# A change to a kernel

A Trainium2 kernel in Tile for eight cores. Each change is traced through the code before it is run; then its result is given, and at the end why.

## The inputs

From the reference program:

~~~python
kernel_name = 'mk_xattn_ffn_d2_seqx_r4_0787e5'
~~~

The reference program's inputs, by name, type and shape, before any split over the cores:

~~~text
x: bfloat16 [2, 1024, 256]
ctx_1024: bfloat16 [2, 77, 256]
L0_xattn_Wq: bfloat16 [256, 16, 64]
L0_xattn_Wk: bfloat16 [256, 16, 64]
L0_xattn_Wv: bfloat16 [256, 16, 64]
L0_xattn_scale_q: bfloat16 [64]
L0_xattn_scale_k: bfloat16 [64]
L0_xattn_Wo: bfloat16 [16, 64, 256]
L0_xattn_bo: bfloat16 [256]
L0_ffn_router_w: bfloat16 [256, 8]
L0_ffn_w_in: bfloat16 [8, 256, 256]
L0_ffn_b_in: bfloat16 [8, 256]
L0_ffn_w_out: bfloat16 [8, 256, 256]
L0_ffn_b_out: bfloat16 [8, 256]
L1_xattn_W: bfloat16 [256, 512]
L1_xattn_b: bfloat16 [256]
L1_ffn_router_w: bfloat16 [8, 256]
L1_ffn_router_b: bfloat16 [8]
L1_ffn_w1: bfloat16 [8, 1024, 256]
L1_ffn_b1: bfloat16 [8, 1024]
L1_ffn_w2: bfloat16 [8, 256, 1024]
L1_ffn_b2: bfloat16 [8, 256]
~~~

## The kernel

This version passes the check below.

~~~python
import concourse.bass as bass
import concourse.tile as tile
from concourse import mybir
BF = mybir.dt.bfloat16
F32 = mybir.dt.float32
ALU = mybir.AluOpType
ACT = mybir.ActivationFunctionType
AX = mybir.AxisListType
P = 128
NT = 2
TOK = 256
D = 256
NH = 16
DH = 64
NK = 77
E = 8
EPS_LN = 1e-5
EPS_RMS = 1e-6
GROUPS = [list(range(8))]
def input_shard_spec():
    all8 = ("core_a", "core_b", "hbm")
    return {
        "x": ("core_a", ("core_b", "hbm"), None),
        "ctx_1024": ("core_a", None, None),
        "L1_ffn_w1": (all8, None, None),
        "L1_ffn_w2": (all8, None, None),
    }
class Need:
    def __init__(self, *keys, on="pe", behind=None, slack=0.0, hold=0.0, guard=None, **res):
        self.keys, self.res, self.on = keys, res, on
        self.behind, self.slack, self.hold, self.guard = behind, slack, hold, guard
class Cost:
    def __init__(self, pe=0.0, act=0.0, dve=0.0, pool=0.0, lat=0.0, key=None, rel=None):
        self.pe, self.act, self.dve, self.pool, self.lat = pe, act, dve, pool, lat
        self.key, self.rel = key, rel or {}
class Sched:
    def __init__(self, res):
        self.streams, self.done = [], {}
        self.res = {k: [0.0] * n for k, n in res.items()}
        self.clk = dict(pe=0.0, act=0.0, dve=0.0, pool=0.0)
    def add(self, prio, gen, ready=0.0):
        self.streams.append([prio, len(self.streams), ready, gen, next(gen)])
    def ready(self, s):
        t = s[2]
        if s[4].guard and not s[4].guard():
            return None
        for k in s[4].keys:
            if k not in self.done:
                return None
            t = max(t, self.done[k])
        if s[4].behind:
            t = max(t, self.clk[s[4].behind] - s[4].slack)
        for r, n in s[4].res.items():
            free = sorted(self.res[r])
            if len(free) < n:
                return None
            t = max(t, free[n - 1])
        return t
    def run(self):
        while self.streams:
            cand = []
            for s in self.streams:
                r = self.ready(s)
                if r is not None:
                    cand.append([max(r, self.clk[s[4].on]), s[0], s[1], s])
            if not cand:
                assert all(s[4].guard for s in self.streams), [
                    (s[3].__name__, s[4].keys, s[4].res) for s in self.streams if not s[4].guard
                ]
                return
            for c in cand:
                if c[3][4].hold and c[1] >= 28:
                    for d in cand:
                        if d[1] < 20 and c[0] < d[0] < c[0] + c[3][4].hold:
                            c[0] = d[0] + 0.01
            now, _, _, s = min(cand, key=lambda c: c[:3])
            for r, n in s[4].res.items():
                self.res[r] = sorted(self.res[r])[n:]
            if s[4].on == "pe" and now > self.clk["pe"] + 0.4:
                self.awake(now - self.clk["pe"] - 0.3)
                self.clk["pe"] = now - 0.3
            c = next(s[3])
            t = now
            if c.pe:
                t = self.clk["pe"] = now + c.pe
                t += 0.1
            for e in ("act", "dve", "pool"):
                w = getattr(c, e)
                if w:
                    t = self.clk[e] = max(t, self.clk[e]) + w
                    t += 0.06
            t += c.lat
            for r, n in c.rel.items():
                self.res[r] += [t] * n
            if c.key is not None:
                self.done[c.key] = t
            s[2] = t
            try:
                s[4] = next(s[3])
            except StopIteration:
                self.streams.remove(s)
def kernel(tc, ins, outs):
    nc = tc.nc
    from contextlib import ExitStack
    with ExitStack() as ctx:
        const = ctx.enter_context(tc.tile_pool(name="const", bufs=1))
        work = ctx.enter_context(tc.tile_pool(name="work", bufs=2))
        small = ctx.enter_context(tc.tile_pool(name="small", bufs=4))
        hpool = ctx.enter_context(tc.tile_pool(name="hpool", bufs=4))
        psum = ctx.enter_context(
            tc.tile_pool(name="psum", bufs=7, space=bass.MemoryType.PSUM)
        )
        idle = ctx.enter_context(
            tc.tile_pool(name="idle", bufs=1, space=bass.MemoryType.PSUM)
        )
        def ps(shape, dt=F32):
            return psum.tile(shape, dt, tag="ps", name="ps")
        nc.scalar.preload_act_table_set("abs_reciprocal_sqrt_and_small")
        wake = const.tile([P, 2 * P], BF, name="wake")
        nc.vector.memset(wake[:], 0.0)
        ident = const.tile([P, P], BF, name="ident")
        nc.gpsimd.memset(ident[:], 1.0)
        nc.gpsimd.affine_select(
            out=ident[:], in_=ident[:], compare_op=ALU.is_equal, fill=0.0, base=0,
            pattern=[[-1, P]], channel_multiplier=1,
        )
        negh = const.tile([P, 1], F32, name="negh")
        nc.vector.memset(negh[:], -0.5)
        epsr = const.tile([P, 1], F32, name="epsr")
        nc.vector.memset(epsr[:], EPS_RMS)
        ones64 = const.tile([P, P], BF, name="ones64")
        nc.vector.memset(ones64[:], 0.0)
        nc.vector.memset(ones64[0:64, 0:64], 1.0)
        nc.vector.memset(ones64[64:128, 64:128], 1.0)
        inv128 = const.tile([P, P], BF, name="inv128")
        nc.vector.memset(inv128[:], 1.0 / 128)
        onesc = const.tile([P, 1], BF, name="onesc")
        nc.vector.memset(onesc[:], 1.0)
        kTb = const.tile([P, 8, 2, NK], BF, name="kTb")
        nc.vector.memset(kTb[:], 0.0)
        v1 = const.tile([NK, NH, DH + 1], BF, name="v1")
        nc.vector.memset(v1[:, :, DH:DH + 1], 1.0)
        def load_w(name, eng, view, shape):
            t = const.tile(shape, BF, name=name)
            eng.dma_start(out=t[:], in_=view)
            return t
        def qkv_view(name):
            return ins[name][:, :, :].rearrange("(p k) h e -> p k (h e)", k=2)
        wi_v = ins["L0_ffn_w_in"][:, :, :].rearrange("e (p k) h -> p e k h", k=2)
        wo_v = ins["L0_ffn_w_out"][:, :, :].rearrange("e (p m) d -> p e m d", m=2)
        xs = load_w("xs", nc.sync, ins["x"][0, :, :].rearrange("(t p) d -> p t d", p=P), [P, NT, D])
        cs = load_w("cs", nc.scalar, ins["ctx_1024"][0, :, :], [NK, D])
        sqk = const.tile([64, 2], BF, name="sqk")
        for i, nm in enumerate(("L0_xattn_scale_q", "L0_xattn_scale_k")):
            nc.scalar.dma_start(out=sqk[:, i:i + 1], in_=ins[nm][:].unsqueeze(1))
        wk = load_w("wk", nc.sync, qkv_view("L0_xattn_Wk"), [P, 2, 1024])
        wq = load_w("wq", nc.sync, qkv_view("L0_xattn_Wq"), [P, 2, 1024])
        wv = load_w("wv", nc.sync, qkv_view("L0_xattn_Wv"), [P, 2, 1024])
        w1n = load_w(
            "w1n", nc.sync,
            ins["L1_ffn_w1"][0, :, :].rearrange("(p j) d -> p j d", j=8), [P, 8, D],
        )
        w2n = load_w(
            "w2n", nc.sync,
            ins["L1_ffn_w2"][0, :, :].rearrange("(q p) h -> p q h", p=P), [P, 2, 1024],
        )
        wo = load_w(
            "wo", nc.sync,
            ins["L0_xattn_Wo"][:, :, :].rearrange("h e d -> (h e) d").rearrange("(c p) d -> p c d", p=P),
            [P, 8, D],
        )
        lw = load_w(
            "lw", nc.sync, ins["L1_xattn_W"][:, :].rearrange("(q p) d -> p q d", p=P), [P, 2, 512]
        )
        win, wout = [], []
        for q in range(2):
            win.append(load_w(f"win{q}", nc.sync, wi_v[:, 4 * q:4 * q + 4], [P, 4, 2, D]))
            wout.append(load_w(f"wout{q}", nc.sync, wo_v[:, 4 * q:4 * q + 4], [P, 4, 2, D]))
        sel = const.tile([P, 8, NK], BF, name="sel")
        xnT = const.tile([P, 2, TOK], BF, name="xnT")
        cT = const.tile([P, 2, NK], BF, name="cT")
        qnT = const.tile([P, 8, TOK], BF, name="qnT")
        mts = [[const.tile([P, P], BF, name=f"mt{t}{h}") for h in range(2)] for t in range(NT)]
        for t in range(NT):
            for h in range(2):
                nc.gpsimd.memset(mts[t][h][:], 0.0)
        mT = [const.tile([P, TOK], BF, name=f"mT{h}") for h in range(2)]
        PT = const.tile([NK, 8, 2, TOK], BF, name="PT")
        x1 = const.tile([P, NT, D], F32, name="x1")
        x1T = [const.tile([P, 2, P], BF, name=f"x1T{t}") for t in range(NT)]
        x2 = const.tile([P, NT, D], F32, name="x2")
        x2b = const.tile([P, NT, D], F32, name="x2b")
        x3 = const.tile([P, NT, D], F32, name="x3")
        x3T = const.tile([P, 2, TOK], BF, name="x3T")
        x4 = const.tile([P, NT, D], F32, name="x4")
        yb = [const.tile([P, D], BF, name=f"yb{t}") for t in range(NT)]
        binT = const.tile([P, 2, E], F32, name="binT")
        b1T = const.tile([P, 8, E], F32, name="b1T")
        rw1 = const.tile([P, 2, E], BF, name="rw1")
        lwT = const.tile([P, 4, D], BF, name="lwT")
        mb = const.tile([P, 2, P], BF, name="mb")
        sc = const.tile([P, 1], F32, name="sc")
        sc2 = const.tile([P, 2], F32, name="sc2")
        twice = const.tile([64, 2, 64], BF, name="twice")
        nc.vector.tensor_copy(out=twice[:], in_=ident[0:64, 0:64].unsqueeze(1).to_broadcast([64, 2, 64]))
        wsrc = [const.tile([P, 8, P], BF, name=f"wsrc{i}") for i in range(4)]
        wall = [const.tile([P, 8, 1024], BF, name=f"wall{i}") for i in range(4)]
        S = Sched(dict(ps=7, rms=3, h0=16, h1=6, h2=3))
        wps = idle.tile([P, 2 * P], F32, name="wps")
        def awake(us):
            for _ in range(int(us / 0.22)):
                nc.tensor.matmul(wps[:], lhsT=wake[:, 0:P], rhs=wake[:], start=True, stop=True)
        S.awake = awake
        for k, t in dict(
            x=2.3, ctx=2.5, wk=4.3, wq=5.9, sqk=5.9, wv=7.5, w1n=9.1, w2n=10.7, wo=12.6,
            lw=13.4, win0=17.0, win1=20.0, p0=26.0, p1=32.0, p2=38.0, p3=44.0,
        ).items():
            S.done[k] = t
        def layernorm(xin, keep=None):
            yield Need(on="dve", hold=0.35)
            st = small.tile([P, 6], F32, name="st")
            nc.vector.bn_stats(out=st[:], in_=xin)
            if keep is not None:
                nc.scalar.copy(out=keep, in_=xin)
            mv = small.tile([P, 2], F32, name="mv")
            nc.vector.bn_aggr(out=mv[:], in_=st[:])
            ve = small.tile([P, 1], F32, name="ve")
            nc.vector.tensor_scalar_add(out=ve[:], in0=mv[:, 1:2], scalar1=EPS_LN)
            rs = small.tile([P, 1], F32, name="rs")
            nc.gpsimd.tensor_tensor(out=rs[:], in0=ve[:], in1=negh[:], op=ALU.pow)
            yield Cost(dve=0.75, pool=0.6, lat=0.1)
            yield Need(on="dve", hold=0.35)
            xn = work.tile([P, D], BF, name="xn", bufs=3)
            nc.vector.tensor_scalar(
                out=xn[:], in0=xin, scalar1=mv[:, 0:1], scalar2=rs[:],
                op0=ALU.subtract, op1=ALU.mult,
            )
            yield Cost(dve=0.3)
            return xn
        def transpose_x(xn, dst, strided, key, rel=0):
            yield Need(ps=1)
            pt = ps([P, 2, P], BF)
            for k in range(2):
                src = xn[:].rearrange("p (a k) -> p k a", k=2)[:, k] if strided else xn[:, k * P:(k + 1) * P]
                nc.tensor.transpose(pt[:, k, :], src, ident[:])
            nc.vector.tensor_copy(out=dst, in_=pt[:])
            yield Cost(pe=0.12, dve=0.2, rel=dict(ps=1 + rel), key=key)
        small_in = {}
        def s_load():
            yield Need("xnT0", "xnT1", on="pool")
            bob = load_w("bob", nc.gpsimd, ins["L0_xattn_bo"][:].partition_broadcast(P), [P, D])
            rw0 = load_w(
                "rw0", nc.gpsimd,
                ins["L0_ffn_router_w"][:, :].rearrange("(p k) e -> p k e", k=2), [P, 2, E],
            )
            binr = load_w("binr", nc.gpsimd, ins["L0_ffn_b_in"][:, :], [E, D])
            bout = load_w("bout", nc.gpsimd, ins["L0_ffn_b_out"][:, :], [E, D])
            rw1r = load_w("rw1r", nc.gpsimd, ins["L1_ffn_router_w"][:, :], [E, D])
            b1r = load_w("b1r", nc.gpsimd, ins["L1_ffn_b1"][:, :], [E, 1024])
            b2r = load_w("b2r", nc.gpsimd, ins["L1_ffn_b2"][:, :], [E, D])
            lbb = load_w("lbb", nc.gpsimd, ins["L1_xattn_b"][:].partition_broadcast(P), [P, D])
            rb1 = load_w("rb1", nc.gpsimd, ins["L1_ffn_router_b"][:].partition_broadcast(P), [P, E])
            small_in.update(bob=bob, rw0=rw0, binr=binr, bout=bout, rw1r=rw1r, b1r=b1r, b2r=b2r, lbb=lbb, rb1=rb1)
            yield Cost(pool=9.0, lat=4.5, key="smalls")
        def s_x(t):
            yield Need("x", on="dve")
            yield Cost()
            xn = yield from layernorm(xs[:, t, :])
            yield from transpose_x(xn, xnT[:, :, t * P:(t + 1) * P], True, f"xnT{t}")
        def s_c():
            yield Need("ctx", ps=1)
            pt = ps([P, 2, 80], BF)
            for k in range(2):
                nc.tensor.transpose(
                    pt[:, k, 0:NK], cs[:].rearrange("n (a k) -> n k a", k=2)[:, k], ident[0:NK, 0:NK]
                )
            nc.vector.tensor_copy(out=cT[:], in_=pt[:, :, 0:NK])
            yield Cost(pe=0.12, dve=0.15, rel=dict(ps=1), key="cT")
            yield Need("smalls", ps=1)
            mp = ps([P, 2])
            for k in range(2):
                nc.tensor.matmul(
                    mp[:, k:k + 1], lhsT=cs[:, k * P:(k + 1) * P], rhs=onesc[0:NK, :], start=True, stop=True
                )
            nc.vector.tensor_scalar(
                out=mb[:], in0=mp[:].unsqueeze(2).to_broadcast([P, 2, P]), scalar1=1.0 / NK, scalar2=None,
                op0=ALU.mult,
            )
            yield Cost(pe=0.1, dve=0.4, rel=dict(ps=1), key="mb")
        def s_sel():
            yield Need("xnT0", "xnT1", on="dve")
            nc.vector.tensor_scalar(
                out=sel[:], in0=ident[:, 0:8].unsqueeze(2).to_broadcast([P, 8, NK]),
                scalar1=-1.0, scalar2=None, op0=ALU.mult,
            )
            yield Cost(dve=0.39, key="sel")
        def s_sc():
            yield Need("sqk", ps=1)
            pt = ps([P, 2])
            nc.tensor.matmul(pt[:], lhsT=twice[:].rearrange("p a e -> p (a e)"), rhs=sqk[:], start=True, stop=True)
            nc.vector.tensor_scalar(
                out=sc2[:], in0=pt[:], scalar1=0.3535533905932738, scalar2=None, op0=ALU.mult
            )
            nc.vector.tensor_tensor(out=sc[:], in0=sc2[:, 0:1], in1=sc2[:, 1:2], op=ALU.mult)
            yield Cost(pe=0.05, dve=0.3, rel=dict(ps=1), key="sc")
        def inv_rms(src, shape):
            n = shape[1] * shape[2]
            sq = work.tile(shape, BF, name="sq", bufs=3)
            nc.scalar.activation(out=sq[:], in_=src, func=ACT.Square)
            return sq
        def inv_rms2(sq, shape):
            sp = ps(shape)
            nc.tensor.matmul(sp[:], lhsT=ones64[:], rhs=sq[:], start=True, stop=True)
            rr = work.tile(shape, F32, name="rr", bufs=3)
            nc.scalar.activation(
                out=rr[:], in_=sp[:], func=ACT.Abs_reciprocal_sqrt, scale=1.0 / DH, bias=epsr[:]
            )
            return rr
        def s_q(t, g):
            tok = slice(t * P, (t + 1) * P)
            yield Need(f"xnT{t}", "wq", ps=2, rms=1)
            qp = ps([P, 4, P])
            for i in range(4):
                c = 4 * g + i
                for k in range(2):
                    nc.tensor.matmul(
                        qp[:, i, :], lhsT=wq[:, k, c * P:(c + 1) * P], rhs=xnT[:, k, tok],
                        start=(k == 0), stop=(k == 1),
                    )
            sq = inv_rms(qp[:], [P, 4, P])
            yield Cost(pe=0.5, act=0.5)
            yield Need()
            rr = inv_rms2(sq, [P, 4, P])
            nc.vector.tensor_tensor(out=qnT[:, 4 * g:4 * g + 4, tok], in0=qp[:], in1=rr[:], op=ALU.mult)
            if (t, g) == (1, 1):
                dummy = small.tile([1, 1], F32, name="dummy")
                nc.scalar.activation(out=dummy[:], in_=rr[0:1, 0, 0:1], func=ACT.Exp, scale=0.0)
                S.done["roots"] = 0.0
            yield Cost(pe=0.26, act=0.57 if (t, g) != (1, 1) else 1.9, dve=0.6, rel=dict(ps=2, rms=1), key=f"q{t}{g}")
        def s_k(b):
            yield Need("cT", "wk", ps=2, rms=1)
            kp = ps([P, 4, NK])
            for i in range(4):
                c = 4 * b + i
                for k in range(2):
                    nc.tensor.matmul(
                        kp[:, i, :], lhsT=wk[:, k, c * P:(c + 1) * P], rhs=cT[:, k, :],
                        start=(k == 0), stop=(k == 1),
                    )
            sq = inv_rms(kp[:], [P, 4, NK])
            yield Cost(pe=0.35, act=0.4)
            yield Need()
            rr = inv_rms2(sq, [P, 4, NK])
            yield Cost(pe=0.13, act=0.4)
            yield Need("sc", on="dve")
            for hh in range(2):
                pr = slice(hh * 64, hh * 64 + 64)
                nc.vector.scalar_tensor_tensor(
                    out=kTb[pr, 4 * b:4 * b + 4, hh, :], in0=kp[pr], scalar=sc[pr], in1=rr[pr],
                    op0=ALU.mult, op1=ALU.mult,
                )
            yield Cost(dve=0.9, rel=dict(ps=2, rms=1), key=f"k{b}")
        def s_v(b):
            yield Need("cT", "wv", "mT01", ps=1)
            vp = ps([NK, 512])
            for k in range(2):
                nc.tensor.matmul(
                    vp[:], lhsT=cT[:, k, :], rhs=wv[:, k, b * 512:(b + 1) * 512],
                    start=(k == 0), stop=(k == 1),
                )
            nc.vector.tensor_copy(
                out=v1[:, 8 * b:8 * b + 8, 0:DH], in_=vp[:].rearrange("n (h e) -> n h e", e=DH)
            )
            yield Cost(pe=0.53, dve=0.6, rel=dict(ps=1), key=f"v{b}")
        def s_max(t, b):
            yield Need(f"q{t}{b // 2}", f"k{b // 2}", hold=0.4, ps=1)
            sp = ps([P, 2, 2, NK])
            for i in range(2):
                c = 2 * b + i
                nc.tensor.matmul(
                    sp[:, i], lhsT=qnT[:, c, t * P:(t + 1) * P], rhs=kTb[:, c], start=True, stop=True,
                )
            nc.vector.reduce_max(
                out=mts[t][b // 2][:, 4 * (b % 2):4 * (b % 2) + 4],
                in_=sp[:].rearrange("p i j n -> p (i j) n"), axis=AX.X,
            )
            yield Cost(pe=0.16, dve=0.39, rel=dict(ps=1), key=f"m{t}{b}")
        def s_mT(t, h):
            yield Need(f"m{t}{2 * h}", f"m{t}{2 * h + 1}", ps=1)
            pt = ps([P, P], BF)
            nc.tensor.transpose(pt[:], mts[t][h][:], ident[:])
            nc.vector.tensor_copy(out=mT[h][:, t * P:(t + 1) * P], in_=pt[:])
            yield Cost(pe=0.07, dve=0.15, rel=dict(ps=1), key=f"mT{t}{h}")
        exps = []
        def s_p(t, b):
            h = b // 2
            tok = slice(t * P, (t + 1) * P)
            yield Need(f"mT{t}{h}", "sel", "roots", ps=1)
            sp = ps([NK, 2, 2, P])
            for i in range(2):
                c = 2 * b + i
                for j in range(2):
                    nc.tensor.matmul(
                        sp[:, i, j, :], lhsT=kTb[:, c, j, :], rhs=qnT[:, c, tok], start=True, stop=False
                    )
                    nc.tensor.matmul(
                        sp[:, i, j, :], lhsT=sel[:, 2 * (c % 4) + j, :], rhs=mT[h][:, tok],
                        start=False, stop=True,
                    )
            nc.scalar.activation(out=PT[:, 2 * b:2 * b + 2, :, tok], in_=sp[:], func=ACT.Exp)
            exps.append((t, b))
            if len(exps) == 8:
                dummy = small.tile([1, 1], F32, name="dummy")
                nc.scalar.activation(
                    out=dummy[:], in_=PT[0:1, 2 * b, 0, t * P:t * P + 1], func=ACT.Gelu_apprx_tanh
                )
                S.done["exps"] = 0.0
            yield Cost(pe=0.53, act=0.5 if len(exps) < 8 else 2.0, rel=dict(ps=1), key=f"P{t}{b}")
        ap_, heads = {}, [0, 0]
        def s_av(t, g):
            hl = range(4 * g, 4 * g + 4)
            yield Need(f"P{t}{g}", f"v{g // 2}", hold=0.5, ps=1)
            op = ps([P, 4, DH + 1])
            for i, h in enumerate(hl):
                nc.tensor.matmul(
                    op[:, i, :], lhsT=PT[:, h // 2, h % 2, t * P:(t + 1) * P], rhs=v1[:, h, :],
                    start=True, stop=True,
                )
            rz = small.tile([P, 4], F32, name="rz")
            nc.vector.reciprocal(out=rz[:], in_=op[:, :, DH])
            yield Cost(pe=0.15, dve=0.1, lat=0.1)
            yield Need(on="dve")
            on = work.tile([P, 4, DH], BF, name="on", bufs=6)
            nc.vector.tensor_tensor(
                out=on[:], in0=op[:, :, 0:DH], in1=rz[:].unsqueeze(2).to_broadcast([P, 4, DH]), op=ALU.mult
            )
            yield Cost(dve=0.34, lat=0.1, rel=dict(ps=1))
            yield Need(hold=0.25, ps=1)
            pt = ps([P, 2, P], BF)
            onf = on[:].rearrange("p h e -> p (h e)")
            for c in range(2):
                nc.tensor.transpose(pt[:, c, :], onf[:, c * P:(c + 1) * P], ident[:])
            oT = work.tile([P, 2, P], BF, name="oT", bufs=6)
            nc.vector.tensor_copy(out=oT[:], in_=pt[:])
            yield Cost(pe=0.14, dve=0.2, lat=0.1, rel=dict(ps=1))
            yield Need(f"ap{t}", "wo")
            heads[t] += 1
            for c in range(2):
                nc.tensor.matmul(
                    ap_[t][:], lhsT=oT[:, c, :], rhs=wo[:, 2 * g + c, :], start=False,
                    stop=(heads[t] == 4 and c == 1),
                )
            yield Cost(pe=0.27, key=f"o{t}{g}")
        def s_o(t):
            yield Need("smalls", f"P{t}0", *(["o03"] if t else []), ps=1)
            ap_[t] = ps([P, D])
            nc.tensor.matmul(ap_[t][:], lhsT=ident[:], rhs=xs[:, t, :], start=True, stop=False)
            nc.tensor.matmul(ap_[t][:], lhsT=inv128[:], rhs=small_in["bob"][:], start=False, stop=False)
            yield Cost(pe=0.27, lat=-0.1, key=f"ap{t}")
            yield Need(*[f"o{t}{g}" for g in range(4)], on="dve")
            yield Cost()
            xn = yield from layernorm(ap_[t][:], x1[:, t, :])
            yield from transpose_x(xn, x1T[t][:], True, f"x1T{t}", rel=1)
        def s_route(t, xkey, xT, rw, rbias, name, brow, addto):
            yield Need(xkey, "smalls", "bT", "exps", ps=1)
            rw, brow = small_in.get(rw, rw1), small_in[brow]
            rbias = small_in.get(rbias)
            lp = ps([P, E])
            for k in range(2):
                nc.tensor.matmul(lp[:], lhsT=xT[:, k, :], rhs=rw[:, k, :], start=(k == 0), stop=(k == 1 and rbias is None))
            if rbias is not None:
                nc.tensor.matmul(lp[:], lhsT=inv128[:], rhs=rbias[:], start=False, stop=True)
            mx = small.tile([P, 8], F32, name="mx")
            nc.vector.max(out=mx[:], in_=lp[:])
            yield Cost(pe=0.06, dve=0.08, lat=0.12)
            yield Need(on="dve")
            df = small.tile([P, E], F32, name="df")
            nc.vector.tensor_scalar(out=df[:], in0=lp[:], scalar1=mx[:, 0:1], scalar2=None, op0=ALU.subtract)
            top = small.tile([P, E], F32, name="top")
            nc.vector.tensor_scalar(out=top[:], in0=lp[:], scalar1=mx[:, 1:2], scalar2=None, op0=ALU.is_ge)
            th = small.tile([P, E], F32, name="th")
            nc.scalar.activation(out=th[:], in_=df[:], func=ACT.Tanh, scale=0.5)
            yield Cost(dve=0.28, lat=0.3, rel=dict(ps=1))
            yield Need(on="dve")
            dn = small.tile([P, E], F32, name="dn")
            nc.vector.tensor_scalar(out=dn[:], in0=th[:], scalar1=-1.0, scalar2=1.0, op0=ALU.mult, op1=ALU.add)
            yield Cost(dve=0.08, lat=0.1)
            yield Need(on="dve")
            rd = small.tile([P, E], F32, name="rd")
            nc.vector.reciprocal(out=rd[:], in_=dn[:])
            yield Cost(dve=0.12, lat=0.1)
            yield Need(on="dve")
            pe = small.tile([P, E], F32, name="pe")
            nc.vector.scalar_tensor_tensor(
                out=pe[:], in0=th[:], scalar=1.0, in1=rd[:], op0=ALU.add, op1=ALU.mult
            )
            yield Cost(dve=0.08, lat=0.1)
            def total():
                sm = small.tile([P, 1], F32, name="sm")
                nc.vector.reduce_sum(out=sm[:], in_=pe[:], axis=AX.X)
                yield Cost(dve=0.08, lat=0.1)
                yield Need(on="dve")
                rs = small.tile([P, 1], F32, name="rsm")
                nc.vector.reciprocal(out=rs[:], in_=sm[:])
                return rs
            gate = small.tile([P, E], F32, name="gate")
            gb = small.tile([P, E], BF, name="gb")
            if addto is None:
                yield Need(on="dve")
                nc.vector.tensor_tensor(out=gate[:], in0=pe[:], in1=top[:], op=ALU.mult)
                gates[name] = gate
                yield Cost(dve=0.1, lat=0.1, key=name)
                yield Need(on="dve")
                nc.vector.tensor_copy(out=gb[:], in_=gate[:])
                yield Cost(dve=0.08)
                yield Need(on="dve")
                rsum[t] = yield from total()
                yield Cost(dve=0.08, lat=0.1, key=f"rs{t}")
            else:
                yield Need(on="dve")
                rs = yield from total()
                yield Cost(dve=0.08, lat=0.1)
                yield Need(on="dve")
                nc.vector.scalar_tensor_tensor(
                    out=gate[:], in0=pe[:], scalar=rs[:], in1=top[:], op0=ALU.mult, op1=ALU.mult
                )
                gates[name] = gate
                yield Cost(dve=0.14, lat=0.1, key=name)
                yield Need(on="dve")
                nc.vector.tensor_copy(out=gb[:], in_=gate[:])
                yield Cost(dve=0.08, lat=0.1)
            yield Need(ps=1)
            pt = ps([E, P], BF)
            nc.tensor.transpose(pt[:], gb[:], ident[:])
            gT = small.tile([E, P], BF, name="gT")
            nc.vector.tensor_copy(out=gT[:], in_=pt[:])
            yield Cost(pe=0.06, dve=0.15, rel=dict(ps=1))
            yield Need(ps=1)
            bp = ps([P, D])
            if addto is None:
                nc.tensor.matmul(bp[:], lhsT=gT[:], rhs=brow[:], start=True, stop=False)
                sums[t] = bp
                yield Cost(pe=0.25, key=f"b0{t}")
            else:
                nc.tensor.matmul(bp[:], lhsT=gT[:], rhs=brow[:], start=True, stop=True)
                key = addto(t, bp[:], None)
                yield Cost(pe=0.25, dve=0.4, rel=dict(ps=1), key=key)
        sums, rsum = {}, {}
        gates = {}
        count = {}
        def adder(name, base, acc, total, out):
            def add(t, src, scalar):
                n = count[name, t] = count.get((name, t), 0) + 1
                a = acc[n % 2][:, t, :]
                if n == 2:
                    if scalar is None:
                        nc.vector.tensor_copy(out=a, in_=src)
                    else:
                        nc.vector.tensor_scalar(out=a, in0=src, scalar1=scalar, scalar2=None, op0=ALU.mult)
                else:
                    in1 = (base if n == 1 else acc[n % 2])[:, t, :]
                    if scalar is None:
                        nc.vector.tensor_tensor(out=a, in0=src, in1=in1, op=ALU.add)
                    else:
                        nc.vector.scalar_tensor_tensor(
                            out=a, in0=src, scalar=scalar, in1=in1, op0=ALU.mult, op1=ALU.add
                        )
                if n < total:
                    return None
                nc.vector.tensor_tensor(out=out(t), in0=acc[0][:, t, :], in1=acc[1][:, t, :], op=ALU.add)
                return f"{name}{t}"
            return add
        add1 = adder("y", x3, [x2b, x4], 17, lambda t: yb[t][:])
        def s_f0(t, e):
            yield Need(f"x1T{t}", "bT", "exps", f"win{e // 4}", behind="act", slack=1.0, ps=1, h0=1)
            wi = win[e // 4][:, e % 4]
            hp = ps([P, 2, P])
            for m in range(2):
                for k in range(2):
                    nc.tensor.matmul(
                        hp[:, m, :], lhsT=wi[:, k].rearrange("p (a m) -> p m a", m=2)[:, m],
                        rhs=x1T[t][:, k, :], start=(k == 0), stop=(k == 1),
                    )
            hT = hpool.tile([P, 2, P], BF, name="hT0", bufs=16)
            for m in range(2):
                nc.scalar.activation(
                    out=hT[:, m, :], in_=hp[:, m, :], func=ACT.Gelu_apprx_tanh, bias=binT[:, m, e:e + 1]
                )
            yield Cost(pe=0.22, act=0.51, rel=dict(ps=1))
            by_dve = t == 0 and e % 2 == 0
            yield Need(f"g0{t}", behind="dve" if by_dve else "act", slack=1.0, ps=1)
            yp = ps([P, D])
            for m in range(2):
                nc.tensor.matmul(
                    yp[:], lhsT=hT[:, m, :], rhs=wout[e // 4][:, e % 4, m, :],
                    start=(m == 0), stop=(m == 1),
                )
            ys = work.tile([P, D], BF, name="ys", bufs=4)
            gate = gates[f"g0{t}"][:, e:e + 1]
            if by_dve:
                nc.vector.tensor_scalar(out=ys[:], in0=yp[:], scalar1=gate, scalar2=None, op0=ALU.mult)
                yield Cost(pe=0.27, dve=0.4, lat=0.1, rel=dict(ps=1, h0=1))
            else:
                nc.scalar.activation(out=ys[:], in_=yp[:], func=ACT.Copy, scale=gate)
                yield Cost(pe=0.27, act=0.36, lat=0.1, rel=dict(ps=1, h0=1))
            yield Need(f"b0{t}")
            done0[t] += 1
            nc.tensor.matmul(sums[t][:], lhsT=ident[:], rhs=ys[:], start=False, stop=done0[t] == E)
            yield Cost(pe=0.14, key=f"f{t}{e}")
        done0 = [0, 0]
        def s_join(t):
            yield Need(f"rs{t}", *[f"f{t}{e}" for e in range(E)], on="dve")
            nc.vector.scalar_tensor_tensor(
                out=x2[:, t, :], in0=sums[t][:], scalar=rsum[t][:], in1=x1[:, t, :], op0=ALU.mult, op1=ALU.add
            )
            yield Cost(dve=0.4, lat=0.1, rel=dict(ps=1), key=f"x2{t}")
        def s_l1(t):
            yield Need("lwT", "mb", f"x2{t}", ps=2)
            lp = ps([P, D])
            for k in range(2):
                nc.tensor.matmul(lp[:], lhsT=mb[:, k, :], rhs=lwT[:, 2 + k, :], start=(k == 0), stop=False)
            nc.tensor.matmul(lp[:], lhsT=inv128[:], rhs=small_in["lbb"][:], start=False, stop=False)
            yield Cost(pe=0.33, lat=-0.4)
            xn = yield from layernorm(x2[:, t, :])
            x2T = work.tile([P, 2, P], BF, name="x2T")
            yield Need()
            pt = ps([P, 2, P], BF)
            for k in range(2):
                nc.tensor.transpose(pt[:, k, :], xn[:, k * P:(k + 1) * P], ident[:])
            nc.vector.tensor_copy(out=x2T[:], in_=pt[:])
            yield Cost(pe=0.12, dve=0.2, rel=dict(ps=1))
            yield Need()
            for k in range(2):
                nc.tensor.matmul(lp[:], lhsT=x2T[:, k, :], rhs=lwT[:, k, :], start=False, stop=(k == 1))
            nc.vector.tensor_tensor(out=x3[:, t, :], in0=lp[:], in1=x2[:, t, :], op=ALU.add)
            yield Cost(pe=0.22, dve=0.4, rel=dict(ps=1))
            xn = yield from layernorm(x3[:, t, :])
            yield from transpose_x(xn, x3T[:, :, t * P:(t + 1) * P], False, f"x3T{t}")
        started = {(half, e): set() for half in range(2) for e in range(E)}
        def s_f1(half, e, ts):
            n = len(ts) * P
            tag = f"h{len(ts)}"
            tok = slice(ts[0] * P, ts[0] * P + n)
            per = 512 // n
            w1v = wall[2 * half][:, e].rearrange("p (k i h) -> p k i h", k=2, i=4)
            w2v_ = wall[2 * half + 1][:, e].rearrange("p (i d) -> p i d", i=4)
            taken = started[half, e]
            yield Need(
                *[f"x3T{t}" for t in ts], f"p{2 * half}", "bT", guard=lambda: not taken.intersection(ts), behind="act", slack=0.6, ps=4 // per, **{tag: 1},
            )
            taken.update(ts)
            hT = hpool.tile([P, 4, n], BF, name="hT1", tag=tag, bufs=6 if n == P else 3)
            for g in range(4 // per):
                hp = ps([P, per, n])
                for i in range(per):
                    j = g * per + i
                    for k in range(2):
                        nc.tensor.matmul(
                            hp[:, i, :], lhsT=w1v[:, k, j, :], rhs=x3T[:, k, tok],
                            start=(k == 0), stop=(k == 1),
                        )
                for i in range(per):
                    j = g * per + i
                    nc.scalar.activation(
                        out=hT[:, j, :], in_=hp[:, i, :], func=ACT.Gelu_apprx_tanh,
                        bias=b1T[:, 4 * half + j, e:e + 1],
                    )
            yield Cost(
                pe=8 * 0.0004167 * n, act=4 * (0.358 if n == 256 else 0.251),
                lat=-0.4 if n == 256 else 0, rel=dict(ps=4 // per),
            )
            for ti, t in enumerate(ts):
                yield Need(f"g1{t}", f"p{2 * half + 1}", behind="dve", slack=0.7, ps=1)
                yp = ps([P, D])
                for j in range(4):
                    nc.tensor.matmul(
                        yp[:], lhsT=hT[:, j, ti * P:(ti + 1) * P], rhs=w2v_[:, j, :],
                        start=(j == 0), stop=(j == 3),
                    )
                key = add1(t, yp[:], gates[f"g1{t}"][:, e:e + 1])
                rel = dict(ps=1)
                lat = -0.56
                if ti == len(ts) - 1:
                    rel[tag] = 1
                    lat = 0
                yield Cost(pe=0.43, dve=0.4, lat=lat, rel=rel, key=key)
        def s_w1(half):
            yield Need("w1n", "exps" if half else "k1", behind="act", slack=0.1, ps=1)
            pt = ps([P, 2, 4, P], BF)
            for k in range(2):
                for i in range(4):
                    nc.tensor.transpose(pt[:, k, i, :], w1n[:, 4 * half + i, k * P:(k + 1) * P], ident[:])
            nc.scalar.copy(out=wsrc[2 * half][:], in_=pt[:].rearrange("p k i h -> p (k i) h"))
            yield Cost(pe=0.53, act=0.92, rel=dict(ps=1), key=f"ws{2 * half}")
        def s_w2(half):
            w2v = w2n[:].rearrange("p q (a j) -> p q j a", j=8)
            yield Need("w2n", "exps" if half else "k1", behind="act", slack=0.1, ps=1)
            pt = ps([P, 4, 2, P], BF)
            for i in range(4):
                for q in range(2):
                    nc.tensor.transpose(pt[:, i, q, :], w2v[:, q, 4 * half + i], ident[:])
            nc.scalar.copy(out=wsrc[2 * half + 1][:], in_=pt[:].rearrange("p i q h -> p (i q) h"))
            yield Cost(pe=0.53, act=0.92, rel=dict(ps=1), key=f"ws{2 * half + 1}")
        def s_bc():
            yield Need("ws0", on="pool")
            with tc.collective(
                replica_groups=GROUPS, shared_outs=[w[:] for w in wall], sems=4
            ) as cc:
                yield Cost()
                incs = []
                for i in range(4):
                    yield Need(f"ws{i}", on="pool")
                    incs.append(cc.remote_dma_broadcast_einops(
                        wall[i][:], wsrc[i][:].rearrange("p a b -> p (a b)"),
                        remote_sem=cc.sems[i], repeat="R p f -> S p R f",
                    ))
                    yield Cost()
                yield Need(on="pool")
                for i in range(4):
                    cc.wait_inc(cc.sems[i], incs[i], acquire=[wall[i][:]])
            yield Cost(key="sent")
        ov = outs[0][:, :, :].rearrange("b s d -> (b s) d").rearrange("(r t p) d -> t p r d", t=NT, p=P)
        def s_out():
            yield Need("g10", "g11", "sent", on="pool")
            ev = [const.tile([P, 8, D], BF, name=f"ev{t}", tag=("wq", "wk")[t]) for t in range(NT)]
            with tc.collective(
                replica_groups=GROUPS, shared_outs=[e_[:] for e_ in ev], sems=2
            ) as cc:
                yield Cost()
                for t in range(NT):
                    yield Need(f"y{t}", on="pool")
                    inc = cc.remote_dma_broadcast_einops(
                        ev[t][:], yb[t][:], remote_sem=cc.sems[t], repeat="R p f -> S p R f"
                    )
                    cc.wait_inc(cc.sems[t], inc, acquire=[ev[t][:]])
                    nc.sync.dma_start(out=ov[t], in_=ev[t][:])
                    yield Cost()
        def s_small():
            yield Need("smalls", ps=1)
            pt = ps([P, 12, E], BF)
            for m in range(2):
                nc.tensor.transpose(
                    pt[:, m, :], small_in["binr"][:].rearrange("e (a m) -> e m a", m=2)[:, m], ident[0:E, 0:E]
                )
            for j in range(8):
                nc.tensor.transpose(
                    pt[:, 2 + j, :], small_in["b1r"][:].rearrange("e (a j) -> e j a", j=8)[:, j], ident[0:E, 0:E]
                )
            for k in range(2):
                nc.tensor.transpose(pt[:, 10 + k, :], small_in["rw1r"][:, k * P:(k + 1) * P], ident[0:E, 0:E])
            nc.vector.tensor_copy(out=binT[:], in_=pt[:, 0:2])
            nc.vector.tensor_copy(out=b1T[:], in_=pt[:, 2:10])
            nc.vector.tensor_copy(out=rw1[:], in_=pt[:, 10:12])
            yield Cost(pe=0.4, dve=0.4, rel=dict(ps=1), key="bT")
        def s_lw():
            yield Need("lw", "exps", "o03", behind="act", ps=1)
            pt = ps([P, 4, 2, P], BF)
            for kk in range(4):
                for q in range(2):
                    nc.tensor.transpose(pt[:, kk, q, :], lw[:, q, kk * P:(kk + 1) * P], ident[:])
            nc.scalar.copy(out=lwT[:], in_=pt[:].rearrange("p a q e -> p a (q e)"))
            yield Cost(pe=0.53, act=0.92, rel=dict(ps=1), key="lwT")
        for t in range(NT):
            S.add(0, s_x(t))
        S.add(1, s_c())
        S.add(1, s_sc())
        S.add(1, s_sel())
        S.add(0.5, s_load())
        for b in range(2):
            S.add(2, s_k(b))
        for t in range(NT):
            p = 30 * t
            for g in range(2):
                S.add(3 + 0.1 * g + 5 * t, s_q(t, g))
                S.add(2.5 + p, s_mT(t, g))
            for b in range(4):
                S.add(4 + b * 0.1 + p, s_max(t, b))
                S.add(5 + b * 0.1 + p, s_p(t, b))
            S.add(5.95 + p, s_o(t))
            for g in range(4):
                S.add(6 + p + 0.1 * g, s_av(t, g))
            S.add(10 + p, s_route(t, f"x1T{t}", x1T[t], "rw0", None, f"g0{t}", "bout", None))
            for e in range(E):
                S.add(20 + p + e, s_f0(t, e))
            S.add(11 + p, s_join(t))
            S.add(12 + p, s_l1(t))
            S.add(14 + p, s_route(t, f"x3T{t}", x3T[:, :, t * P:(t + 1) * P], "rw1", "rb1", f"g1{t}", "b2r", add1))
        for b in range(2):
            S.add(4.95, s_v(b))
        for half in range(2):
            S.add(28, s_w1(half))
            S.add(28, s_w2(half))
        S.add(2.2, s_bc())
        S.add(40, s_out())
        S.add(28, s_small())
        S.add(15, s_lw())
        for half in range(2):
            for e in range(E):
                i = half * E + e
                S.add(70 + i, s_f1(half, e, [0, 1]))
                S.add(90 + i, s_f1(half, e, [0]))
                S.add(110 + i, s_f1(half, e, [1]))
        ET = mybir.EngineType
        with tc.manual_schedule(engines={ET.PE, ET.Activation, ET.DVE, ET.Pool}):
            S.run(); import sys; print("DONE", {k: round(v + 8.7, 2) for k, v in S.done.items()}, S.clk, file=sys.stderr)
~~~

## The check

Each version is built for the chip and then run in the instruction-level simulator with its race detector on. The run must end, and the outputs must be finite and agree with the reference within bounds. A version can fail by a data race, a semaphore race, a deadlock, NaN or inf, wrong values, a read of memory that it has not written, or a refusal by the build. The simulator fills memory that was never written with NaN and refuses most reads of bytes that still belong to an earlier tile. Tile gives a tile its slot at its first write; tiles of one tag take their slots in the order in which the code first writes them, while other ready work may be reordered; a deadlock over slots is found when the kernel is built.

## Change 1, to the kernel above

~~~diff
--- before.py
+++ after.py
@@ -194,7 +194,6 @@
         x3T = const.tile([P, 2, TOK], BF, name="x3T")
         x4 = const.tile([P, NT, D], F32, name="x4")
         yb = [const.tile([P, D], BF, name=f"yb{t}") for t in range(NT)]
-        binT = const.tile([P, 2, E], F32, name="binT")
         b1T = const.tile([P, 8, E], F32, name="b1T")
         rw1 = const.tile([P, 2, E], BF, name="rw1")
         lwT = const.tile([P, 4, D], BF, name="lwT")
@@ -246,6 +245,8 @@
             nc.vector.tensor_copy(out=dst, in_=pt[:])
             yield Cost(pe=0.12, dve=0.2, rel=dict(ps=1 + rel), key=key)
         small_in = {}
+        binr = const.tile([P, D], BF, name="binr")
+        nc.vector.memset(binr[:], 0.0)
         def s_load():
             yield Need("xnT0", "xnT1", on="pool")
             bob = load_w("bob", nc.gpsimd, ins["L0_xattn_bo"][:].partition_broadcast(P), [P, D])
@@ -253,14 +254,14 @@
                 "rw0", nc.gpsimd,
                 ins["L0_ffn_router_w"][:, :].rearrange("(p k) e -> p k e", k=2), [P, 2, E],
             )
-            binr = load_w("binr", nc.gpsimd, ins["L0_ffn_b_in"][:, :], [E, D])
+            nc.gpsimd.dma_start(out=binr[0:E, :], in_=ins["L0_ffn_b_in"][:, :])
             bout = load_w("bout", nc.gpsimd, ins["L0_ffn_b_out"][:, :], [E, D])
             rw1r = load_w("rw1r", nc.gpsimd, ins["L1_ffn_router_w"][:, :], [E, D])
             b1r = load_w("b1r", nc.gpsimd, ins["L1_ffn_b1"][:, :], [E, 1024])
             b2r = load_w("b2r", nc.gpsimd, ins["L1_ffn_b2"][:, :], [E, D])
             lbb = load_w("lbb", nc.gpsimd, ins["L1_xattn_b"][:].partition_broadcast(P), [P, D])
             rb1 = load_w("rb1", nc.gpsimd, ins["L1_ffn_router_b"][:].partition_broadcast(P), [P, E])
-            small_in.update(bob=bob, rw0=rw0, binr=binr, bout=bout, rw1r=rw1r, b1r=b1r, b2r=b2r, lbb=lbb, rb1=rb1)
+            small_in.update(bob=bob, rw0=rw0, bout=bout, rw1r=rw1r, b1r=b1r, b2r=b2r, lbb=lbb, rb1=rb1)
             yield Cost(pool=9.0, lat=4.5, key="smalls")
         def s_x(t):
             yield Need("x", on="dve")
@@ -576,18 +577,19 @@
             wi = win[e // 4][:, e % 4]
             hp = ps([P, 2, P])
             for m in range(2):
+                nc.tensor.matmul(
+                    hp[:, m, :], lhsT=binr[:].rearrange("e (a m) -> e m a", m=2)[:, m],
+                    rhs=ident[:, e:e + 1].to_broadcast([P, P]), start=True, stop=False,
+                )
                 for k in range(2):
                     nc.tensor.matmul(
                         hp[:, m, :], lhsT=wi[:, k].rearrange("p (a m) -> p m a", m=2)[:, m],
-                        rhs=x1T[t][:, k, :], start=(k == 0), stop=(k == 1),
+                        rhs=x1T[t][:, k, :], start=False, stop=(k == 1),
                     )
             hT = hpool.tile([P, 2, P], BF, name="hT0", bufs=16)
-            for m in range(2):
-                nc.scalar.activation(
-                    out=hT[:, m, :], in_=hp[:, m, :], func=ACT.Gelu_apprx_tanh, bias=binT[:, m, e:e + 1]
-                )
-            yield Cost(pe=0.22, act=0.51, rel=dict(ps=1))
-            by_dve = t == 0 and e % 2 == 0
+            nc.scalar.activation(out=hT[:], in_=hp[:], func=ACT.Gelu_apprx_tanh)
+            yield Cost(pe=0.4, act=0.36, rel=dict(ps=1))
+            by_dve = t == 0 or e % 2 == 0
             yield Need(f"g0{t}", behind="dve" if by_dve else "act", slack=1.0, ps=1)
             yp = ps([P, D])
             for m in range(2):
@@ -614,22 +616,27 @@
                 out=x2[:, t, :], in0=sums[t][:], scalar=rsum[t][:], in1=x1[:, t, :], op0=ALU.mult, op1=ALU.add
             )
             yield Cost(dve=0.4, lat=0.1, rel=dict(ps=1), key=f"x2{t}")
-        def s_l1(t):
-            yield Need("lwT", "mb", f"x2{t}", ps=2)
-            lp = ps([P, D])
+        lps = {}
+        def s_l1a(t):
+            yield Need("lwT", "mb", f"b0{t}", ps=1)
+            lp = lps[t] = ps([P, D])
             for k in range(2):
                 nc.tensor.matmul(lp[:], lhsT=mb[:, k, :], rhs=lwT[:, 2 + k, :], start=(k == 0), stop=False)
             nc.tensor.matmul(lp[:], lhsT=inv128[:], rhs=small_in["lbb"][:], start=False, stop=False)
-            yield Cost(pe=0.33, lat=-0.4)
+            yield Cost(pe=0.4, key=f"lp{t}")
+        def s_l1(t):
+            yield Need(f"x2{t}", on="dve")
+            yield Cost()
             xn = yield from layernorm(x2[:, t, :])
             x2T = work.tile([P, 2, P], BF, name="x2T")
-            yield Need()
+            yield Need(ps=1)
             pt = ps([P, 2, P], BF)
             for k in range(2):
                 nc.tensor.transpose(pt[:, k, :], xn[:, k * P:(k + 1) * P], ident[:])
             nc.vector.tensor_copy(out=x2T[:], in_=pt[:])
             yield Cost(pe=0.12, dve=0.2, rel=dict(ps=1))
-            yield Need()
+            yield Need(f"lp{t}")
+            lp = lps[t]
             for k in range(2):
                 nc.tensor.matmul(lp[:], lhsT=x2T[:, k, :], rhs=lwT[:, k, :], start=False, stop=(k == 1))
             nc.vector.tensor_tensor(out=x3[:, t, :], in0=lp[:], in1=x2[:, t, :], op=ALU.add)
@@ -685,7 +692,7 @@
                     lat = 0
                 yield Cost(pe=0.43, dve=0.4, lat=lat, rel=rel, key=key)
         def s_w1(half):
-            yield Need("w1n", "exps" if half else "k1", behind="act", slack=0.1, ps=1)
+            yield Need("w1n", "k1", behind="act", slack=0.1, ps=1)
             pt = ps([P, 2, 4, P], BF)
             for k in range(2):
                 for i in range(4):
@@ -694,7 +701,7 @@
             yield Cost(pe=0.53, act=0.92, rel=dict(ps=1), key=f"ws{2 * half}")
         def s_w2(half):
             w2v = w2n[:].rearrange("p q (a j) -> p q j a", j=8)
-            yield Need("w2n", "exps" if half else "k1", behind="act", slack=0.1, ps=1)
+            yield Need("w2n", "k1", behind="act", slack=0.1, ps=1)
             pt = ps([P, 4, 2, P], BF)
             for i in range(4):
                 for q in range(2):
@@ -738,22 +745,17 @@
         def s_small():
             yield Need("smalls", ps=1)
             pt = ps([P, 12, E], BF)
-            for m in range(2):
-                nc.tensor.transpose(
-                    pt[:, m, :], small_in["binr"][:].rearrange("e (a m) -> e m a", m=2)[:, m], ident[0:E, 0:E]
-                )
             for j in range(8):
                 nc.tensor.transpose(
                     pt[:, 2 + j, :], small_in["b1r"][:].rearrange("e (a j) -> e j a", j=8)[:, j], ident[0:E, 0:E]
                 )
             for k in range(2):
                 nc.tensor.transpose(pt[:, 10 + k, :], small_in["rw1r"][:, k * P:(k + 1) * P], ident[0:E, 0:E])
-            nc.vector.tensor_copy(out=binT[:], in_=pt[:, 0:2])
             nc.vector.tensor_copy(out=b1T[:], in_=pt[:, 2:10])
             nc.vector.tensor_copy(out=rw1[:], in_=pt[:, 10:12])
             yield Cost(pe=0.4, dve=0.4, rel=dict(ps=1), key="bT")
         def s_lw():
-            yield Need("lw", "exps", "o03", behind="act", ps=1)
+            yield Need("lw", "k1", behind="act", slack=0.1, ps=1)
             pt = ps([P, 4, 2, P], BF)
             for kk in range(4):
                 for q in range(2):
@@ -772,10 +774,10 @@
             p = 30 * t
             for g in range(2):
                 S.add(3 + 0.1 * g + 5 * t, s_q(t, g))
-                S.add(2.5 + p, s_mT(t, g))
+                S.add(2.5 + 14 * t, s_mT(t, g))
             for b in range(4):
-                S.add(4 + b * 0.1 + p, s_max(t, b))
-                S.add(5 + b * 0.1 + p, s_p(t, b))
+                S.add(4 + b * 0.1 + 14 * t, s_max(t, b))
+                S.add(5 + b * 0.1 + 14 * t, s_p(t, b))
             S.add(5.95 + p, s_o(t))
             for g in range(4):
                 S.add(6 + p + 0.1 * g, s_av(t, g))
@@ -784,6 +786,7 @@
                 S.add(20 + p + e, s_f0(t, e))
             S.add(11 + p, s_join(t))
             S.add(12 + p, s_l1(t))
+            S.add(27.5 + p, s_l1a(t))
             S.add(14 + p, s_route(t, f"x3T{t}", x3T[:, :, t * P:(t + 1) * P], "rw1", "rb1", f"g1{t}", "b2r", add1))
         for b in range(2):
             S.add(4.95, s_v(b))
@@ -793,7 +796,7 @@
         S.add(2.2, s_bc())
         S.add(40, s_out())
         S.add(28, s_small())
-        S.add(15, s_lw())
+        S.add(27, s_lw())
         for half in range(2):
             for e in range(E):
                 i = half * E + e
~~~

### Trace

1. The diff, in order.
 - `binT` goes. `binr` becomes a `[P, D]` const tile, memset by DVE, rows 0:8 filled by a gpsimd DMA, and it leaves `small_in`.
 - `s_f0`: a bias matmul per `m` opens each `hp` group; one ACT instruction writes `hT`; `by_dve` goes from `t == 0 and e % 2 == 0` to `t == 0 or e % 2 == 0`. Tag `ys`, 4 slots, is untouched.
 - `s_l1` is split; `s_l1a` takes one `ps` bank into `lps[t]`.
 - `s_w1`, `s_w2`, `s_lw` drop "exps" (and "o03") and need "k1".
 - `s_small` drops two transposes and one copy.
 - Priorities of `s_mT`, `s_max`, `s_p` for t=1 fall from +30 to +14; `s_lw` goes 15 to 27.

2. Does the bias matmul give the right values? lhsT is `binr` as [128, 128], column step 2. The rhs `ident[:, e:e + 1].to_broadcast([P, P])` is 1 on partition e and 0 elsewhere. The product at (j, n) is `binr[e, 2j+m]`, what the old `binT[:, m, e]` held. Rows 8 to 127 are zero from the memset, so no NaN enters the sum. Both operands are bf16 in SBUF.

3. Can the second `start=True` in the `hp` bank harm the first group? `hp` is [P, 2, P] fp32, 1 KiB, one bank. m=0 runs start, add, add(stop) before m=1 starts. The Trainium skill's PSUM page says `first_mm` clears bits and not data, and m=0 has no later add. Harmless.

4. Who writes `binr` before its first read? The memset is emitted before `S.run()`; the DMA is in `s_load` under "smalls". `s_f0` needs "bT", and `s_small` gives that only after "smalls". The name is closed over directly. Tile orders the DMA after the memset and the matmul after both.

5. `s_small` leaves `pt[:, 0:2]` unwritten. The remaining copies read `pt[:, 2:10]` and `pt[:, 10:12]`, both written. No reader of `binT` remains.

6. Bank count for `s_l1a`/`s_l1`: one taken for `lp`, one for `pt`; `pt` is given back after its copy and `lp` after the add into `x3`. That balances. Long holders are at most `ap_[1]`, two `sums` and two `lps`, five of seven, and streams needing one bank can still move. "mb" implies "smalls", so `lbb` exists. `lps[t]` is set before key `lp{t}`. No scheduler stall follows.

7. Do the earlier `scalar.copy` evacuations in `s_w1(1)`, `s_w2(1)` and `s_lw` upset the tables between Exp and Gelu? Copy is filler in every set by the Trainium skill's ScalarE page. Their sources are w1n, w2n and lw, loaded by DMA; wsrc and lwT are separate const tiles.

8. The `by_dve` hunk. `ys` has `bufs=4`. A `ys` slot frees only after `nc.tensor.matmul(sums[t][:], lhsT=ident[:], rhs=ys[:] ...)`, emitted after `yield Need(f"b0{t}")`. Key `b0{t}` comes at the end of `s_route`, after these DVE steps: `gb`, the `sm` reduce, the `rsm` reciprocal, and the `gT` copy. `ys` writes need only `g0{t}`. Question: can five `ys` writes of one t be emitted before the `gT` copy, with the fifth on DVE? DVE runs strictly in order and the schedule is manual. Such a fifth write waits on PE's use of the first `ys`, which follows the `bp` matmul, which reads `gT`, written later on that same DVE queue. That would be a cycle.

9. Old t=1: every `ys` went to ACT, so a blocked fifth write held only ACT, and `gb`, `sm`, `rsm`, `gT` ran on DVE regardless. No cycle was possible there. New t=1: e = 0, 2, 4, 6 write on DVE.

10. t=0 by the scheduler's clocks. When x1T0 is ready, the route takes about 2.1 us to `g00`, and PE meanwhile issues hp groups at 0.4 each. About five have gone by then, and the sixth keeps PE busy some 0.4 past `g00`. In that time `gb`, `sm` and `rsm` are chosen, their times being earlier. After one yp the transpose of `gb` ties at PE's clock and wins on priority 10 against 21. The `gT` copy is then emitted after one or two `ys`, so t=0 seems to get through. A delay of `g00` by about 1 us from `s_o(1)`'s layernorm would undo that.

11. t=1. `f0(0)` puts eight 0.4 us writes on DVE, admitted at `clk["dve"] - 1.0`, while route(1) steps run at `clk["dve"]`. Route(1) therefore lags. Its hp groups run through PE and ACT meanwhile (h0 has 16 slots), so all eight hT can be ready before `g01`. PE is then largely free.

12. Let DVE be at 0 when the gate is emitted; `g01` is done at 0.16.
 - `gb` wins the tie at 0.16 (40 against 50): DVE 0.24, next step ready at 0.30.
 - yp e0 at 0.16: PE 0.43, DVE 0.93. The reduce moves to 0.93.
 - yp e1 at 0.43 on ACT: PE 0.70.
 - yp e2 at 0.70, since 0.93 - 1.0 does not bind: PE 0.97, DVE 1.33. The reduce moves to 1.33.
 - yp e3 at 0.97 on ACT: PE 1.24.
 - yp e4 at 1.24, before 1.33: the fifth `ys`, on DVE, emitted before `sm`, `rsm` and `gT`.
 Banks do not stop it: e0's bank returns at 1.09.

13. Would interleaved work break that? `s_join(0)` and `s_l1(0)` also use DVE, which delays the route's three remaining passes at least as much as the yps, while the ACT-bound yps e1, e3, e5, e7 do not wait for DVE at all. Four ACT writes filling the slots and then e0 on DVE is the same cycle. PE work inserted in the gap could still save it, as in step 10.

14. Secondary: `oT` has 6 slots for 8 uses, all waiting on `ap{t}`, which waits on "smalls" (late by the model). Pulling t=1's `s_p` forward lets `s_av(1)` fill them sooner. A seventh `oT` copy on DVE followed by PE work needing a later DVE write would also close a cycle. The clocks are too uncertain to settle this one.

15. Weighing: values, initialisation, PSUM groups and operands hold up. The exposed place is `ys` with four slots and its writes newly on DVE for t=1, ahead of the DVE chain that frees them. It depends on modelled clocks, so it is likely and not certain. The forecast is a deadlock over slots, found at build.

Verdict before the run: it deadlocks (chance of passing: 42 in 100).

### Result

The version deadlocked.

~~~text
concourse.bass_interp.DeadlockException: Deadlock detected!
Tile ys_796 (needed by I-797, InstTensorScalarPtr from kernel.py::603) is waiting for a slot of tag 'ys' (without tag= or offset=, a tile's tag is its name) of pool 'work' (bufs=4); all of that tag's slots are held by ys_776, ys_781, ys_786, ys_791.
If the tiles on a line above must be live at the same time, raise bufs= for their tag or give some of them another tag.
Core 0, ins I-811, InstTensorScalarPtr from kernel.py::603 deadlocked waiting for instruction I-797, InstTensorScalarPtr from kernel.py::603 to start in instruction I-811
Core 0, ins I-825, InstTensorScalarPtr from kernel.py::603 deadlocked waiting for instruction I-811, InstTensorScalarPtr from kernel.py::603 to start in instruction I-825
Core 0, ins I-844, InstReciprocal from kernel.py::505 deadlocked waiting for instruction I-832, InstTensorScalarPtr from kernel.py::603 to start in instruction I-844
Core 0, ins I-848, InstTensorCopy from kernel.py::537 deadlocked waiting for instruction I-844, InstReciprocal from kernel.py::505 to start in instruction I-848
Core 0, ins I-853, InstTensorCopy from kernel.py::445 deadlocked waiting for instruction I-848, InstTensorCopy from kernel.py::537 to start in instruction I-853
Core 0, ins I-855, InstMatmult from kernel.py::542 deadlocked waiting for instruction I-848, InstTensorCopy from kernel.py::537 to complete in instruction I-855
Core 0, ins I-857, InstMatmult from kernel.py::443 deadlocked waiting for instruction I-855, InstMatmult from kernel.py::542 to start in instruction I-857
Core 0, ins I-858, InstMatmult from kernel.py::443 deadlocked waiting for instruction I-855, InstMatmult from kernel.py::542 to start in instruction I-858
Core 0, ins I-858, InstMatmult from kernel.py::443 deadlocked waiting for inst
~~~

## Trying a fix

Step 8 found it: ys_796 is the fifth tile of tag 'ys' against `bufs=4`, and the blocked DVE write I-797 stands before I-844 (`rsm`), the `gT` copy I-848 and matmul I-855. Still, pending `oT` transposes I-857 and I-858 place it at t=0. Eight slots cover one t.

~~~diff
--- before.py
+++ after.py
@@ -598,5 +598,5 @@
                     start=(m == 0), stop=(m == 1),
                 )
-            ys = work.tile([P, D], BF, name="ys", bufs=4)
+            ys = work.tile([P, D], BF, name="ys", bufs=8)
             gate = gates[f"g0{t}"][:, e:e + 1]
             if by_dve:
~~~

All eight `ys` of one t can now be written before its `gT` copy, so DVE reaches that copy. The t=1 writes come only after `g01`, long after `b00` lets PE free the t=0 slots. Four more slots cost 2 KiB per partition, to about 204 of the roughly 208 KiB usable. A slot fault in another tag, such as `oT`, could still show, but at most four of t=1 should be pending there. Chance of passing: 85 in 100.

The patched version passed the check.

The pass confirms that eight slots let DVE reach the `gT` copy; nothing was run on a chip. The patch cures the fault for the check, adds no order, keeps every part of the change and gives up only 2 KiB per partition. The 204 KiB total is an estimate that the pass does not measure. `Sched` still counts no `ys` slots, nor the six of `oT`, so a later shift of priorities could expose either.

## Why change 1 failed

The rule, from code and message, is that DVE runs in its emitted order, so a write that waits for a slot holds back every later DVE step, even the one that would free it. Before the change the odd experts of t=0 wrote `ys` on ACT, so only four writes of that t stood on DVE, and a blocked ACT write did not stand in DVE's own queue. That was no guarantee: e4 of t=0 already wrote on DVE, and as a fifth write ahead of the `gT` copy it could have closed the same cycle. The first kernel relied on the order that `Sched` emitted.

On a chip. The build stops while the instructions are being ordered, so no program exists and nothing reaches a chip.

The trace in hindsight. The forecast was right: step 8 found the cycle, `ys` held until a matmul that needs a later DVE copy. The half was wrong: it met t=0, not t=1.

Step 9 goes too far in "No cycle was possible there". A blocked ACT write holds back later ACT steps, so an `hT` write behind it could hold PE at a `yp` matmul placed before the transpose of `gb`, which the `gT` copy needs. The emitted order avoided this, not the choice of ACT alone.

Step 10 is false: "The `gT` copy is then emitted after one or two `ys`". All eight came first: the four slot holders, I-797, I-811, I-825 and I-832, and only then the reciprocal I-844. Its claim that `rsm` is chosen while the sixth hp group keeps PE busy is false too, since I-844 is that reciprocal.

Step 12 is false: "PE 0.97, DVE 1.33". PE ends at 0.97, plus 0.1 and 0.4 gives 1.47. Its conclusion survives, since 1.24 is still earlier.

Step 15 is false in tying the fault to "newly on DVE for t=1"; t=0's odd experts moved too.

Step 14's `oT` doubt was not met; the patched version leaves `oT` at six slots and passed. Steps 10 to 13 rested on modelled clocks.

To carry over. When a change moves more writers of a small-`bufs` tag onto an in-order engine, check whether the instruction that frees a slot depends on a later instruction of that same engine, separately for each token tile.
